# A change to a kernel

A Trainium2 kernel in Tile. Each change is traced through the code before it is run; then its result is given, and at the end why.

## The kernel

This version passes the check below. Parts that the changes do not touch are left out, as marked.

~~~python
from contextlib import ExitStack
import concourse.bass as bass
import concourse.tile as tile
from concourse import mybir
from concourse.masks import make_identity
from concourse._compat import with_exitstack
F32 = mybir.dt.float32
BF = mybir.dt.bfloat16
I32 = mybir.dt.int32
AF = mybir.ActivationFunctionType
ALU = mybir.AluOpType
AX = mybir.AxisListType
# ... lines 13 to 20 left out
def general_path(
# ... lines 22 to 31 left out
    edge_w: bass.AP,
    edge_b: bass.AP,
    out: bass.AP,
):
    nc = tc.nc
    P = 128
    N, D = x.shape
    E, A = edge_attr.shape
    L, R = weights.shape[:2]
    NT = (N + P - 1) // P
    NP = NT * P
    K = R * NP
    HI = K // P
# ... lines 45 to 49 left out
    A1 = A + 1
    W = A + 3
# ... lines 52 to 54 left out
    const = ctx.enter_context(tc.tile_pool(name="const", bufs=1))
# ... lines 56 to 69 left out
    ident_b = const.tile([P, P], BF, name="ident_b")
# ... lines 71 to 80 left out
    before = const.tile([P, P], F32, name="before")
    nc.vector.tensor_scalar(before, rel, 0.0, None, op0=ALU.is_gt)
    after = const.tile([P, P], F32, name="after")
    nc.vector.tensor_scalar(after, rel, 0.0, None, op0=ALU.is_lt)
# ... lines 85 to 90 left out
    ew_sb = const.tile([A1, D], F32, name="ew_sb")
    nc.scalar.dma_start(ew_sb[:A, :], edge_w)
    nc.scalar.dma_start(ew_sb[A:A1, :], edge_b[None, :])
# ... lines 94 to 103 left out
    GA = 8
    with tc.tile_pool(name="keys", bufs=1) as keys, tc.tile_pool(name="hot", bufs=3) as hot, \
            tc.tile_pool(name="hist", bufs=1, space=PSUM) as hist_p:
# ... lines 107 to 111 left out
        for c0 in range(0, width, 2048):
            c1 = min(width, c0 + 2048)
            zeroed.append(nc.sync.dma_start(flat[:, c0:c1], zero[:, :c1 - c0]))
# ... lines 115 to 131 left out
        lo = keys.tile([EP, ET], BF, name="lo")
        nc.vector.tensor_copy(lo, lo_i)
        hi = keys.tile([EP, ET], BF, name="hi")
# ... lines 135 to 141 left out
        iota_b = keys.tile([P, HI if HI > P else P], BF, name="iota_b")
        nc.gpsimd.iota(iota_b, pattern=[[1, iota_b.shape[1]]], base=0, channel_multiplier=0,
                       allow_small_or_imprecise_dtypes=True)
        before_b = keys.tile([P, P], BF, name="before_b")
        nc.vector.tensor_copy(before_b, before)
        def one_hots(t0, g):
            oh_lo = hot.tile([EP, GA, P], BF, name="oh_lo")
            nc.vector.tensor_tensor(oh_lo[:, :g], iota_b[:EP, None, :P].to_broadcast([EP, g, P]),
                                    lo[:, t0:t0 + g, None].to_broadcast([EP, g, P]), op=ALU.is_equal)
            oh_hi = hot.tile([EP, GA, HI], BF, name="oh_hi")
            nc.vector.tensor_tensor(oh_hi[:, :g], iota_b[:EP, None, :HI].to_broadcast([EP, g, HI]),
                                    hi[:, t0:t0 + g, None].to_broadcast([EP, g, HI]), op=ALU.is_equal)
# ... lines 154 to 171 left out
        while step < HI:
# ... lines 173 to 176 left out
        nc.tensor.matmul(first_p, before, count, start=True, stop=False)
        nc.tensor.matmul(first_p, ones, cur, start=False, stop=True)
        first = keys.tile([P, HI], F32, name="first")
        nc.vector.tensor_copy(first, first_p)
        used_p = hist_p.tile([P, HI], F32, name="used_p")
        nc.tensor.matmul(used_p, ident, first, start=True, stop=False, skip_group_check=True)
# ... lines 183 to 185 left out
        with tc.tile_pool(name="rank", bufs=3) as rank, \
                tc.tile_pool(name="rank_p", bufs=2, space=PSUM) as rank_p:
            for t0 in range(0, ET, GA):
                g = min(GA, ET - t0)
                rec = rank.tile([EP, GA, W], F32, name="rec", bufs=4)
                nc.sync.dma_start(rec[:, :g, :A],
                                  edge_attr.rearrange("(p t) a -> p t a", p=EP)[:, t0:t0 + g, :])
                nc.scalar.activation(rec[:, :g, A:], meta[:, t0:t0 + g, :], AF.Copy)
                oh_lo, oh_hi = one_hots(t0, g)
                for h0 in range(0, g, 4):
                    h = min(4, g - h0)
                    row_p = rank_p.tile([P, 4, P], F32, name="row_p")
                    for i in range(h):
                        c = t0 + h0 + i
                        nc.tensor.matmul(row_p[:, i, :EP], lo[:, c:c + 1].to_broadcast([EP, P]),
# ... lines 201 to 204 left out
                    same = rank.tile([EP, 4, P], BF, name="same")
                    nc.vector.tensor_tensor(
                        same[:, :h, :EP], row_p[:EP, :h, :EP],
                        lo[:, t0 + h0:t0 + h0 + h, None].to_broadcast([EP, h, EP]), op=ALU.is_equal)
                    nc.vector.tensor_mul(same[:, :h, :EP], same[:, :h, :EP],
                                         before_b[:EP, None, :EP].to_broadcast([EP, h, EP]))
                    for i0 in range(0, h, 2):
                        n = min(2, h - i0)
                        at_p = rank_p.tile([EP, 2, HI], F32, name="at_p")
                        for i in range(i0, i0 + n):
# ... lines 215 to 217 left out
                            nc.tensor.matmul(used_p, oh_lo[:, j, :], oh_hi[:, j, :], start=False,
                                             stop=(t0 + j == ET - 1), skip_group_check=True)
# ... lines 220 to 228 left out
                for i in range(g):
# ... lines 230 to 234 left out
                    puts.append(put)
    with tc.tile_pool(name="prep1", bufs=1) as prep1, tc.tile_pool(name="prep", bufs=3) as prep, \
            tc.tile_pool(name="prep_p", bufs=2, space=PSUM) as prep_p:
# ... lines 238 to 270 left out
        done = prep1.tile([P, 1], F32, name="done")
        nc.vector.tensor_scalar(done, row_f, 0.0, None, op0=ALU.is_gt)
        for c0 in range(0, T, 200):
            c1 = min(T, c0 + 200)
            to_p = prep_p.tile([P, 200, 2], F32, name="to_p")
            for t0 in range(c0, c1, 4):
                h = min(4, c1 - t0)
                oh = prep.tile([P, 4, P], F32, name="oh_seg")
                nc.vector.tensor_tensor(oh[:, :h], iota_f[:, None, :].to_broadcast([P, h, P]),
                                        seg[:, t0:t0 + h, None].to_broadcast([P, h, P]), op=ALU.is_equal)
# ... lines 281 to 288 left out
            nc.vector.tensor_scalar(row_i[:, c0:c1], row_s[:, :c1 - c0], done, nowhere,
# ... lines 290 to 292 left out
    edge = ctx.enter_context(tc.tile_pool(name="edge", bufs=3))
# ... lines 294 to 297 left out
    def edge_phase(l, x_rows, readers):
        with tc.tile_pool(name=f"edge_p{l}", bufs=3, space=PSUM) as edge_p:
            last, puts = None, []
            for t0 in range(0, T, 2):
                if t0 % GA == 0:
                    g = min(GA, T - t0)
                    at = edge.tile([A1, GA, P], F32, name="at", bufs=2)
                    nc.sync.dma_start(at[:, :g, :].rearrange("a g p -> a (g p)"),
                                      attr_t[:, t0 * P:(t0 + g) * P])
                xs = edge.tile([P, 2, D], F32, name="xs", bufs=2)
                ew_p = edge_p.tile([P, 2, D], F32, name="ew_p")
                for i in range(2):
# ... lines 310 to 313 left out
                    nc.tensor.matmul(ew_p[:, i, :], at[:, t % GA, :], ew_sb, start=True, stop=True)
                oh = edge.tile([P, 2, P], F32, name="oh")
                nc.vector.tensor_tensor(oh, iota_f[:, None, :].to_broadcast([P, 2, P]),
                                        seg[:, t0:t0 + 2, None].to_broadcast([P, 2, P]), op=ALU.is_equal)
# ... lines 318 to 322 left out
                for i in range(2):
                    if last is None:
# ... lines 325 to 331 left out
                for i in range(2):
# ... lines 333 to 338 left out
                    puts.append(put)
# ... lines 340 to 345 left out
    def node_phase(l, w_sb, x_in, x_out, puts):
        loads = []
        rows = sums.rearrange("(r c p) d -> c p r d", r=R, p=P)
        with tc.tile_pool(name=f"node_p{l}", bufs=2, space=PSUM) as node_p:
            for c in range(NT):
                n = P if c < NT - 1 else NLAST
                h = node.tile([P, R, D], F32, name="h", bufs=2)
                loads.append(nc.sync.dma_start(h, rows[c]))
                after_all(loads[-1], puts)
                hs = node.tile([P, R, D], F32, name="hs")
                nc.vector.tensor_mul(hs, h, inv[:, c::NT, None].to_broadcast([P, R, D]))
# ... lines 357 to 370 left out
                if x_out is not None:
# ... lines 372 to 380 left out
                nc.scalar.activation(std, mv[:, 1:2], AF.Sqrt, bias=eps)
# ... lines 382 to 393 left out
def ordered_path(ctx, tc, x, attr_laid, A, weights, roots, biases, edge_w, edge_b, out, src, src_i, seg, place_i, consts, x_root,
                 first_rows, nodes, meta, flag, keep, filled, ready_ats):
    nc = tc.nc
    P = 128
    N, D = x.shape
    E = src.shape[0]
    L, R = weights.shape[:2]
# ... lines 401 to 403 left out
    U = T // 2
    assert OCT * A == P
# ... lines 406 to 413 left out
    order, _, _, least, most = schedule(N, E, 1, 0)
    reach = []
    for u, (lo, hi) in enumerate(zip(least, most)):
        if u < order[0]:
            reach.append((ASIDE + lo, ASIDE + hi))
        elif lo // RING == hi // RING:
            reach.append((lo % RING, hi % RING))
        else:
            reach.append((0, RING - 1))
# ... lines 423 to 426 left out
    oh_all = [dram.tile([P, 4 * WK], BF, name=f"oh_all{q}") for q in range(-(-U // 2))]
# ... lines 428 to 430 left out
    early_pool = only.enter_context(tc.tile_pool(name="first", bufs=1, side="right"))
    ew_sb, bias, seed = staged(x_root)
    blank = early_pool.tile([P, D + 2], F32, name="blank")
# ... lines 434 to 436 left out
    zero, eps, full_ones = filled
    def zero_acc(n0, n1):
        nc.scalar.activation(acc[:, :, :, n0:n1], zero[:, :, None, None].to_broadcast([P, DC + 1, R, n1 - n0]), AF.Copy)
# ... lines 440 to 443 left out
    def zero_rows():
        for rows_of in x_mid:
            nc.sync.dma_start(rows_of[N - P:N, :], x_all[:, NT - 1, :])
    src_r = big.tile(list(src_i.shape), I32, name="src_r")
# ... lines 448 to 450 left out
    edge = ctx.enter_context(tc.tile_pool(name="edge", bufs=2))
# ... lines 452 to 456 left out
    r_pool = ctx.enter_context(tc.tile_pool(name="r_p", bufs=1, space=PSUM))
    def load_x(c0):
        n = min(6, NT - 1 - c0)
        if n > 0:
            nc.scalar.dma_start(x_all[:, c0:c0 + n, :], x[c0 * P:(c0 + n) * P, :].rearrange("(c p) d -> p c d", p=P))
        if c0 + 6 >= NT - 1:
            last = N - (NT - 1) * P
            nc.scalar.dma_start(x_all[:last, NT - 1, :], x[N - last:, :])
    def load_root(l):
        r_sb = wpool.tile([P, DC, D], F32, name="r_sb")
        nc.sync.dma_start(r_sb, roots[l].rearrange("(c p) e -> p c e", p=P))
        b_sb = wpool.tile([P, D], F32, name="b_sb")
        nc.sync.dma_start(b_sb, biases[l:l + 1, :].to_broadcast([P, D]))
        return r_sb, b_sb
    def load_at(g):
        if g in ready_ats:
            return ready_ats.pop(g)
        at = early_pool.tile([P, GROUP // 2, P], F32, name="at", bufs=2)
# ... lines 475 to 483 stand in the diff
    class_f = early_pool.tile([P, zt], F32, name="class_f")
    rank = early_pool.tile([P, zt], BF, name="rank")
    aside = early_pool.tile([P, 3 * SETTLE], F32, name="aside")
    slot_f = early_pool.tile([P, 3 * SETTLE], F32, name="slot_f")
    over_f = early_pool.tile([P, 3 * SETTLE], F32, name="over_f")
    iota_c = early_pool.tile([P, classes], BF, name="iota_c")
    before = early_pool.tile([P, P], BF, name="before")
    total = early_pool.tile([P, 4, classes], BF, name="total")
    hots, seats = {}, {}
    taken_by = schedule(N, E, 1, 0)[1]
    sort_at = [SORT_AT + 1]
    while len(sort_at) <= -(-zt // 3):
        sort_at.append(min(p for p in range(sort_at[-1] + SORT_EVERY, U)
                           if not any(s <= p <= s + 4 for s in taken_by)))
    it_is = [0]
    def sort_begin():
        mine = src_i[:, :zt]
        nc.gpsimd.iota(iota_c, pattern=[[1, classes]], base=0, channel_multiplier=0, allow_small_or_imprecise_dtypes=True)
# ... lines 502 to 512 left out
    def sort_clear(j, n):
        t0, t1 = classes * j // n, classes * (j + 1) // n
        nc.sync.dma_start(table[t0 * P:t1 * P, :].rearrange("(t p) w -> p t w", p=P)[FILLED:],
                          blank[FILLED:, None, :].to_broadcast([P - FILLED, t1 - t0, D + 2]))
# ... lines 517 to 520 left out
    def sort_hot(g):
        hots[g] = early_pool.tile([P, 3, classes], BF, name="sort_hot")
        nc.vector.tensor_copy(total[:, 0], total[:, 3])
        for i, t in enumerate(tiles_in(g)):
            nc.vector.tensor_scalar(hots[g][:, i], iota_c, class_f[:, t:t + 1], None, op0=ALU.is_equal)
            nc.vector.tensor_add(total[:, i + 1], total[:, i], hots[g][:, i])
    def sort_count(g):
# ... lines 528 to 531 left out
        nc.tensor.matmul(flat, full_ones, total[:, :n].rearrange("p t w -> p (t w)"), start=False, stop=True)
# ... lines 533 to 545 left out
    def sort_end():
        most_p = o_pool.tile([P, 2, D], F32, name="o_p")
        crowd = early_pool.tile([P, 3], F32, name="crowd")
        nc.vector.tensor_reduce(crowd[:, 0:1], rank, AX.X, ALU.max)
        nc.tensor.transpose(most_p[:1, 0, :P], crowd[:, 0:1], ident)
        nc.tensor.matmul(most_p[:1, 1, :classes], full_ones[:, 0:1], total[:, len(tiles_in(-(-zt // 3) - 1))],
# ... lines 552 to 567 left out
        if it in sort_at[:-1]:
# ... lines 569 to 573 left out
    def find_rows(k):
        mine = src_i[:, 2 * order[0]:2 * (order[0] + EARLY)]
        to, of, here, back = ((src_r, src_i, N - P, N), (src_e, mine, N - 2 * P, N - P))[k // 4]
# ... lines 577 to 583 left out
    def load_came():
        e = 2 * P * order[0]
        nc.sync.dma_start(came_i.rearrange("p t e -> p (t e)"),
                          src[e:e + 2 * EARLY * P][None, :].to_broadcast([P, 2 * EARLY * P]))
# ... lines 588 to 600 left out
    def open_late():
# ... lines 602 to 604 left out
        ident_b = late_pool.tile([P, P], BF, name="ident_b")
        nc.vector.tensor_copy(ident_b, ident)
    def layer(l, r_sb, b_sb, ats, early, ready, pools):
        h_pool = pools.enter_context(tc.tile_pool(name="h_p", bufs=2, space=PSUM))
        ew_pool = pools.enter_context(tc.tile_pool(name="ew_p", bufs=OCT // 2, space=PSUM))
        share = 2 if l > 0 else 1
        order, starts, moved, _, _ = schedule(N, E, share, l)
        steps = len(order)
        fetched = [u for u in order if u < ZU]
        nth = {u: g for g, u in enumerate(fetched)}
# ... lines 615 to 622 left out
        xs, ew_ps, ohs, h_ps, h_ss, o_ps, rs = {}, {}, {}, {}, {}, {}, {}
        x0s, mvs, oh_bs, t_ss, places = {}, {}, {}, {}, []
        r_next, ats_next, early_next = (None, None), {}, {}
        at_qs, wide = {}, {}
        seen, h_bank, hot, waiting, summed = [0], {}, {}, [], {}
        (ew_ss, oh_ls, zone), ready_next = ready, ({}, {}, {})
        def first_of(p, n):
            return p == 0 or order[p - 1] // n != order[p] // n
        def opens(u):
            p = order.index(u)
            return p == 0 or span_of[order[p - 1]] != span_of[u]
        def closes(u):
            p = order.index(u)
            return p == steps - 1 or span_of[order[p + 1]] != span_of[u]
        def gather(u):
            if u >= ZU:
                return
            p = order.index(u)
            if p < (EARLY if l else FIRST):
                xs[u // 2] = early[u // 2]
            else:
                if first_of(p, 2):
# ... lines 645 to 666 left out
        def pairs_of(q):
            return range((tiles_of(q) + 1) // 2)
        def tiles_of(q):
            return lots[q - ZU // 2][2] if 2 * q >= ZU else 2 * min(2, U - 2 * q)
        def rows_of(u, i):
            return xs[u // 2][:, u % 2, i, :]
        def load_ew(q, into=None):
# ... lines 674 to 683 left out
            n = len(pairs_of(q))
            into = ew_ss if into is None else into
            into[q] = late_pool.tile([P, 2, 2, D], F32, name="ew_s", bufs=3)
            nc.sync.dma_start(into[q][:, :n].rearrange("p k i d -> p (k i d)"), ew_all[q][:, :n * 2 * D])
        def load_oh(q, into=None):
# ... lines 689 to 691 left out
            into = oh_ls if into is None else into
            into[q] = late_pool.tile([P, 4, WK], BF, name="oh_l", bufs=3)
            nc.sync.dma_start(into[q][:, :n].rearrange("p t w -> p (t w)"), oh_all[q][:, :n * WK])
        def keep_ew(q):
            n = len(pairs_of(q))
            if 2 * q < Z:
                there = early_pool.tile([P, 2, 2, D + 2], F32, name="keep", bufs=KEEP)
                nc.scalar.activation(there[:, :, :, :D], ew_ps[q], AF.Copy)
# ... lines 700 to 702 left out
            ew_s = early_pool.tile([P, 2, 2, D + 2], F32, name="keep", bufs=KEEP).rearrange("p k i w -> p (k i w)")
            ew_s = ew_s[:, :4 * D].rearrange("p (k i d) -> p k i d", k=2, i=2)
            nc.scalar.activation(ew_s[:, :n], ew_ps[q][:, :n], AF.Copy)
            nc.sync.dma_start(ew_all[q][:, :n * 2 * D], ew_s[:, :n].rearrange("p k i d -> p (k i d)"))
        def seed_ew(q):
            n = len(pairs_of(q))
            ew_ps[q] = ew_pool.tile([P, 2, 2, D], F32, name="ew_p")
            if 2 * q >= ZU:
                row_in = zone[q].bitcast(BF).rearrange("p k i w -> p (k i) w")
                for i in range(tiles_of(q)):
                    nc.tensor.matmul(ew_ps[q][:, 0].rearrange("p i d -> p (i d)")[:, i * P:(i + 1) * P],
                                     row_in[:, i, 2 * D + 3:2 * D + 4].to_broadcast([P, P]), ident_b,
                                     start=(i == 0), stop=(i == tiles_of(q) - 1), skip_group_check=True)
                return
            if l > 0:
                nc.scalar.activation(ew_ps[q][:, :n], ew_ss[q][:, :n], AF.Copy)
                return
            if len(ew_ps) > OCT // 2:
                nc.scalar.activation(ew_ps[q][:, :n], seed[:, None, None, :].to_broadcast([P, n, 2, D]), AF.Copy)
        def choose(q):
            n = tiles_of(q)
            hot[q] = late_pool.tile([P, 4, P], F32, name="hot", bufs=2)
            nc.vector.tensor_scalar(hot[q][:, :n].rearrange("p i e -> p (i e)"),
                                    ew_ps[q][:, 0].rearrange("p i d -> p (i d)")[:, :n * P],
                                    node_i[:, 0:1], None, op0=ALU.is_equal)
        def expand(q):
            _, b, n = lots[q - ZU // 2]
# ... lines 730 to 748 stand in the diff
                early_next[u // 2] = room(rooms)[:, :, :, :D]
            gather_pair(nc, early_next[u // 2], x_mid[l][:N, :], src_e, u, order[0], hold=hold_early)
        def complete(q):
            for k in pairs_of(q):
                rest = (r_pool if k else o_pool).tile([P, 2, D], F32, name="r_p" if k else "o_p")
                for i in range(2):
                    nc.tensor.matmul(rest[:, i, :], came[:, 4 * q + 2 * k + i - 2 * order[0], :], x_all[:, 1, :],
                                     start=True, stop=True)
                nc.vector.tensor_add(xs[q][:, k], rest, xs[q][:, k])
        def weigh(q, pairs=None):
            pairs = pairs_of(q) if pairs is None else pairs
            n = 1 if tiles_of(q) == 1 else 2
            there = xs[q][:, pairs.start:pairs.stop, :n]
            nc.vector.tensor_mul(there, ew_ps[q][:, pairs.start:pairs.stop, :n], there)
            nc.scalar.activation(there, there, AF.Relu)
        def weigh_last(q, k):
            for i in range(2):
                there = xs[q][:, k, i, :]
                nc.vector.tensor_mul(there, ew_ps[q][:, k, i, :], there)
                nc.scalar.activation(there, there, AF.Relu)
        def one_hot(q):
# ... lines 770 to 775 left out
            for i in reversed(range(n)):
                at = zone[q][:, i // 2, i % 2, D:D + 1] if q in zone else seg[:, 4 * q + i:4 * q + i + 1]
                nc.vector.tensor_scalar(hots_of[:, i, :].rearrange("p (a b) -> p a b", a=4), iota_w[:, :, :P // 4], at, None,
                                        op0=ALU.is_equal)
            if l == 0:
                oh_bs[q] = early_pool.tile([P, 4, WK], BF, name="oh_b", bufs=3)
# ... lines 782 to 786 left out
        def reduce(u):
# ... lines 788 to 790 left out
            first = opens(u) and part == 0
            if first:
# ... lines 793 to 797 left out
            if turned(span, last):
                for i in range(n):
                    t = u % 2 * 2 + i
                    if l == 0 and u // 2 in wide:
                        summed[u, i] = nc.tensor.matmul(h_p[:w, :D + 1], ohs[u // 2][:, t, :], wide[u // 2][:, u % 2, i, :],
                                         start=(i == 0 and first), stop=(i == n - 1 and closes(u)), skip_group_check=True)
                        continue
                    summed[u, i] = nc.tensor.matmul(h_p[:w, :D], ohs[u // 2][:, t, :], rows_of(u, i),
                                     start=(i == 0 and first), stop=(i == n - 1 and closes(u)), skip_group_check=True)
                    if l == 0:
                        summed[u, i] = nc.tensor.matmul(h_p[:w, D:D + 1], oh_bs[u // 2][:, t, :], full_ones[:, 0:1],
                                         start=False, stop=(i == n - 1 and closes(u)), skip_group_check=True)
                return
            for i in range(n):
                for d in range(CH):
                    summed[u, i] = nc.tensor.matmul(h_p[:, d * w:(d + 1) * w],
                                     rows_of(u, i)[:, d * P:(d + 1) * P] if d < DC else full_ones,
                                     (ohs if d < DC else oh_bs)[u // 2][:, u % 2 * 2 + i, :],
                                     start=(i == 0 and d == 0 and first), stop=(i == n - 1 and closes(u)), skip_group_check=True)
# ... lines 817 to 821 left out
        def turn(span):
# ... lines 823 to 825 left out
            if l == 0:
                nc.tensor.matmul(h_ps[span][:, DC * WK:(DC + 1) * WK], h_ss[span][:WK, D:D + 1].to_broadcast([WK, P]),
                                 ident[:WK, :WK], start=True, stop=True)
        def add(span):
# ... lines 830 to 835 left out
            if u < Z:
                _, alone = nc.values_load_multi_w_load_instructions(
                    place_i[0:1, u:u + 1], engines=[mybir.EngineType.DVE], min_val=0,
                    max_val=ASIDE + 2 * P - 1, skip_runtime_bounds_check_because="it is a place in acc")
                at_place = alone[0]
            else:
                if places[:1] != [u // 8]:
                    u0 = u // 8 * 8
                    _, loaded = nc.values_load_multi_w_load_instructions(
                        place_i[0:1, u0:min(u0 + 8, U)], engines=[mybir.EngineType.DVE], min_val=0,
                        max_val=ASIDE + 2 * P - 1, skip_runtime_bounds_check_because="it is a place in acc")
                    places[:] = [u // 8, *loaded]
                at_place = places[1 + u % 8]
            place = nc.s_assert_within(at_place, *reach[u],
                                       skip_runtime_bounds_check_because="it is a place in acc")
# ... lines 851 to 862 left out
        def root_keep(c):
            nc.vector.tensor_add(x_root[:, at_root[c], :], rs[c][:, 1, :], b_sb)
        def parts_of(c):
            return ((0,), (1, 2)) if c != 1 else ((0,), (1,), (2,))
        def node_mul(c, part):
# ... lines 868 to 871 left out
            for j, r in enumerate(parts_of(c)[part]):
# ... lines 873 to 885 left out
        def clear(slot):
            nc.scalar.activation(acc[:, :CH, :, slot:slot + P],
                                 zero[:, :, None, None].to_broadcast([P, CH, R, P]), AF.Copy)
            if slot == 0:
                nc.scalar.activation(acc[:, :CH, :, RING:ASIDE], zero[:, :, None, None].to_broadcast([P, CH, R, WIN]),
                                     AF.Copy)
        def node_end(c, part):
# ... lines 893 to 897 left out
            root = x_root[:n, at_root[c], :]
            for j, r in enumerate(parts_of(c)[part]):
# ... lines 900 to 911 left out
        def deviate(c):
            n = min(P, N - c * P)
            nc.scalar.activation(mvs[c][:n, 2:3], mvs[c][:n, 1:2], AF.Sqrt, bias=eps[:n])
        def norm(c):
# ... lines 916 to 919 left out
            nc.scalar.activation(x_all[:n, c, :], x_all[:n, c, :], AF.Identity, bias=mv[:n, 0:1], scale=mv[:n, 1:2])
# ... lines 921 to 927 left out
        node_at = {s: c for c, s in enumerate(starts)}
# ... lines 929 to 932 left out
        at_root = {c: (j + 2 * FIRST) % roots_in for j, c in enumerate(turns_of)}
        root_at = {}
        for j, c in enumerate(turns_of):
            step = max(3 + int((steps - 110) * (1 - (1 - j / NT) ** 0.5)), max(root_at, default=-1) + 6)
            if j >= roots_in:
                step = max(step, starts[turns_of[j - roots_in]] + 5)
            assert step + 8 <= starts[c]
            root_at[step] = c
        if l > 0:
            for p, u in enumerate(order):
                if u >= ZU:
                    _, b, n = lots[u // 2 - ZU // 2]
                    assert all(p - WEIGH - 1 < starts[c] for c in range(b, b + n)), (u, p)
        x_at = {(5 * c - 16 if c else -4): c for c in range(0, NT - 1, 6)}
        given_at = {}
        if l == L - 1:
            used = {c: s + 1 for s, c in root_at.items()}
            used[1] = max(used[1], EARLY + 1)
            for p, u in enumerate(order):
                if u >= ZU:
                    _, b, n = lots[u // 2 - ZU // 2]
                    used.update((c, max(used[c], p - WEIGH)) for c in range(b, b + n))
            for c in turns_of:
# ... lines 956 to 961 stand in the diff
                return order[it + k] if 0 <= it + k < steps else None
            if l < L - 1 and 0 <= it + soon - steps < EARLY:
                gather_early(it + soon - steps)
            if l == 0:
                find_step(it)
            if l > 0 and pair(LOAD_OH) is not None and first_of(it + LOAD_OH, 2) and pair(LOAD_OH) < ZU:
# ... lines 968 to 975 stand in the diff
                zero_rows()
            if l == 0 and it in zero_at:
                zero_acc(*zero_at[it])
            if l == 0:
                sort_step(it)
            if l == 0 and it in x_at:
                load_x(x_at[it])
            if it == 10:
                nc.sync.dma_start(w_sb, weights[l].rearrange("r (c p) e -> p (r c) e", p=P))
            if l == L - 1 and it + 3 in given_at:
                load_x0(given_at[it + 3])
            if l == L - 1 and it in given_at:
                c = given_at[it]
                nc.vector.tensor_add(x_all[:, c, :], x_all[:, c, :], x0s[c])
            if l < L - 1 and it == max(max(root_at) + 8, steps - 40):
                r_next = load_root(l + 1)
            if pair(0) is not None:
                reduce(pair(0))
            if l < L - 1 and it == steps:
                if l == 0:
                    open_late()
                for q in dict.fromkeys(u // 2 for u in order_of(N, E, l + 1)[:2 * READY]):
                    load_ew(q, ready_next[0])
                    load_oh(q, ready_next[1])
            if pair(AHEAD) is not None:
# ... lines 1001 to 1009 stand in the diff
                turn(span)
            if it - 6 in root_at:
                root_keep(root_at[it - 6])
            if it == moved:
                move()
            if it - 2 == moved:
                clear(P)
            if it in next_at:
                node_end(next_at[it], 0)
            if it in over_at:
                node_end(over_at[it], 1)
                if over_at[it] == 1:
                    node_end(1, 2)
                clear(slot_of(over_at[it]))
            if it + 1 in node_at and slot_of(node_at[it + 1]) == 0:
                wrap()
            for span in add_at.get(it, ()):
                add(span)
            if pair(WEIGH) is not None and first_of(it + WEIGH, 2):
                if pair(WEIGH) // 2 != order[-1] // 2:
                    weigh(pair(WEIGH) // 2)
            if pair(WEIGH) is not None and pair(WEIGH) // 2 == order[-1] // 2:
                k = pair(WEIGH) % 2
                if pair(WEIGH) == order[-1]:
                    weigh_last(pair(WEIGH) // 2, k)
                else:
                    weigh(pair(WEIGH) // 2, range(k, k + 1))
            if l > 0 and it + WEIGH + 2 < EARLY and pair(WEIGH + 2) is not None and first_of(it + WEIGH + 2, 2):
# ... lines 1038 to 1045 stand in the diff
                root_turn(root_at[it])
            if it - 2 in root_at:
                root_turned(root_at[it - 2])
            if it - 3 in root_at:
                root_mul(root_at[it - 3])
            if it in node_at:
                node_mul(node_at[it], 0)
            if it in next_at:
                node_mul(next_at[it], 1)
                if next_at[it] == 1:
                    node_mul(1, 2)
            if it - 1 in over_at and l == L - 1:
                deviate(over_at[it - 1])
            if it - 3 in over_at and l == L - 1:
                norm(over_at[it - 3])
            if pair(2) is not None and first_of(it + 2, 2) and pair(2) // 2 != order[-1] // 2:
                one_hot(pair(2) // 2)
            if pair(3) is not None and first_of(it + 3, 2) and pair(3) // 2 == order[-1] // 2:
                one_hot(pair(3) // 2)
# ... lines 1065 to 1075 left out
ROOTS = 21
GROUP = 8
ROWS = 8
OCT = 4
PARTS = 3
# ... lines 1081 to 1095 left out
ZONE_AT = 114
ZONE_SPACE = 7.1
# ... lines 1098 to 1106 left out
WEIGH = 2
ASTRAY = 1024
def zone_of(N, E):
    P = 128
    U = -(-E // (2 * P))
    node = lambda e: N * min(1.0, e / E) ** 2
    v = 2
    while v < U and node(2 * P * (v + 2)) * (1 + 6 / (2 * P * (v + 2)) ** 0.5) + 2 <= P:
# ... lines 1115 to 1117 left out
    P = 128
    return -(-int(E * (P / N) ** 0.5 + ASTRAY / 2) // (4 * P)) * 2
def first_pairs(N, E):
    P = 128
    return int((E * (2 * P / N) ** 0.5 - ASTRAY / 2) / (4 * P)) * 2
def first_zone(N, E):
    return -(-E // (2 * 128 * GROUP)) * GROUP
# ... lines 1125 to 1127 left out
def zone_pairs(N, E):
    ZU = first_zone(N, E)
    return [(ZU + 2 * j, ZU + 2 * j + (n + 1) // 2) for j, (_, _, n) in enumerate(lots_of(N))]
def places_of(N, E):
    K = first_pairs(N, E)
    quads = [K + ZONE_AT + int(ZONE_SPACE * j) for j in range(zone_of(N, E) // 2)]
    lots = [K + LOT_AT + int(LOT_SPACE * j + LOT_MORE * j * j) for j in range(len(lots_of(N)))]
    return [w + w % 2 for w in quads], [w + w % 2 for w in lots], K + MIDDLE_AT
def spans_of(N, E):
    P = 128
    U = -(-E // (2 * P))
    K = first_pairs(N, E)
    Z = zone_of(N, E)
    last = last_pairs(N, E)
    quads, lots, middle = places_of(N, E)
    stops = {K, last, last + 5, middle, *quads, *lots}
    node = lambda e: N * min(1.0, e / E) ** 2
    spans, u = [(v, v + 2) for v in range(0, Z, 2)], Z
    while u < U:
        v = u + 1
        while v < U and v not in stops:
# ... lines 1149 to 1152 left out
        spans.append((u, v))
# ... lines 1154 to 1160 left out
def order_of(N, E, l):
    U = -(-E // 256)
    K = first_pairs(N, E)
# ... lines 1164 to 1166 left out
    order = list(range(K, U)) + list(range(K - 1, last - 1, -1))
    where = lambda w: order.index(min(u for u in opening if u >= w))
    quads, lots, middle = places_of(N, E)
    if l == 0:
        for w, u in zip(quads, range(0, Z, 2)):
            at = where(w)
            order[at:at] = (u, u + 1)
    else:
        for w, (u, v) in zip(lots, zone_pairs(N, E)):
            at = where(w)
            order[at:at] = range(u, v)
    at = where(middle)
    order[at:at] = range(last - 1, Z - 1, -1)
    return order
def stages(N, E, share, l):
    order = order_of(N, E, l)
    last = last_pairs(N, E)
    at = {u: p for p, u in enumerate(order)}
    spans = sorted(spans_in(N, E, l), key=lambda s: min(at[s[0]], at[s[1] - 1]))
    opens = [min(at[u], at[v - 1]) for u, v in spans]
    closes = [max(at[u], at[v - 1]) for u, v in spans]
    taken, turns, added, banks = {}, {}, {}, {}
    groups, n = [], 0
    while n < len(spans):
        m = n + 1
        while m < min(n + share, len(spans)) and closes[m] - closes[m - 1] <= 4:
            m += 1
        groups.append(range(n, m))
        n = m
    for k, group in enumerate(groups):
        done = closes[group[-1]]
        late = k + 2 < len(groups)
        some = any(turned(spans[n], last) for n in group)
        by = min(opens[groups[k + 2][0]] - 1, done + (4 if some else 3)) if late else 0
        if spans[group[-1]][1] == -(-E // 256):
            by = 0
        by = max(by, done + 1 + some)
        for j, n in enumerate(group):
# ... lines 1205 to 1207 left out
            if turned(s, last):
                turns[s] = max(done + 1, by - 1)
                taken[s] = max(done + 1, turns[s] - 1)
            elif late and j < len(group) - 1:
                added[s] = max(done + 1, by - 1)
# ... lines 1213 to 1215 left out
def schedule(N, E, share, l):
    P = 128
    U = -(-E // (2 * P))
    NT = -(-N // P)
    K = first_pairs(N, E)
    last = last_pairs(N, E)
    spans = spans_in(N, E, l)
    order = order_of(N, E, l)
    added = {s: p + 1 for s, p in stages(N, E, share, l)[2].items()}
    done = []
    for c in range(NT):
        edges = E * min(1.0, (P * (c + 1) / N) ** 0.5)
        u = U if c == NT - 1 else min(U, -(-int(edges) // (2 * P)) + 4)
        done.append(max(added[s] for s in spans if K <= s[0] < U and (s[0] < u or s[0] == K)))
# ... lines 1230 to 1234 left out
    moved = done[1] + 1
# ... lines 1236 to 1238 left out
    for c in range(2, NT):
        if starts[0] is None and ready <= max(done[c] + 2, step + 4):
            step = starts[0] = max(ready, step + 4)
        apart = 2 if c > NT - QUICK and step == starts[c - 1] else 4
        step = starts[c] = max(done[c] + paces(c, NT), step + apart)
    if starts[0] is None:
        step = starts[0] = max(ready, step + 4)
    starts[1] = max(max(added.values()), step + 4)
    for s in spans:
        u, p = s[0], added[s]
        if u >= U:
            assert p <= starts[0]
        elif u >= K:
            assert all(p <= starts[c] or least[u] >= P * (c + 1) for c in range(2, NT))
            assert p <= moved or least[u] >= 2 * P
            assert all(p < starts[c] or least[u] >= P * c for c in range(8, NT, 8))
            for b in range(RING // P + 1, (most[u] + WIN - 1) // P + 1):
                assert (moved + 2 if b - RING // P == 1 else starts[b - RING // P] + 4) < p
        else:
            assert most[u] <= 2 * P and p <= starts[1] and (p <= starts[0] or u >= last)
    return order, starts, moved, least, most
def room(rooms):
    rooms.append(rooms.pop(0))
    return rooms[-1]
def staged(x_root):
# ... lines 1264 to 1270 stand in the diff
        t = 2 * (u - u0) + i
        got = nc.gpsimd.indirect_dma_start(
            out=xs[:, u % 2, i, :], out_offset=None, in_=x_rows[:, :],
            in_offset=bass.IndirectOffsetOnAxis(ap=src_i[:, t:t + 1], axis=0))
        if hold:
            hold(got, u, i)
        if after:
            after()
@with_exitstack
def kernel_body(ctx, tc, x, src, dst, edge_attr, edge_type, weights, roots, biases, edge_w,
                            edge_b, attr_laid, src_laid, dst_laid, type_laid, out):
    nc = tc.nc
    P = 128
    N, D = x.shape
    E = src.shape[0]
    NT = (N + P - 1) // P
    TC = src_laid.shape[1]
    T = (E + P - 1) // P
    T -= T % -2
    U = T // 2
    assert 3 * WIN <= P
    K = schedule(N, E, 1, 0)[0][0]
    keep = ctx.enter_context(tc.tile_pool(name="keep", bufs=1))
# ... lines 1294 to 1298 left out
    for name, width, value, kind in (("zero_o", 1, 0.0, F32), ("eps", 1, EPS, F32), ("full_ones", P, 1.0, BF)):
        filled.append(keep.tile([P, width], kind, name=name))
# ... lines 1301 to 1309 left out
    place_i = keep.tile([1, U], I32, name="place_i")
    flag = keep.tile([1, 1], I32, name="flag")
    meta = keep.tile([P, 2 * zone_of(N, E), 2], F32, name="meta")
    next_i = keep.tile([P, 1], F32, name="next_i")
    nc.vector.tensor_scalar(next_i, node_i, float(P), None, op0=ALU.add)
    x_root = keep.tile([P, ROOTS, D], F32, name="x_root")
    with tc.tile_pool(name="look", bufs=1) as look, tc.tile_pool(name="look_p", bufs=2, space=PSUM) as look_p, \
            tc.manual_schedule():
        nc.sync.dma_start(src_f, src_laid[:, 2 * K:2 * (K + FIRST)])
        nc.sync.dma_start(src_i, src_laid)
        dst_raw = look.tile([P, TC], I32, name="dst_raw")
        nc.scalar.dma_start(dst_raw, dst_laid)
        typ_raw = look.tile([P, TC], I32, name="typ_raw")
        nc.sync.dma_start(typ_raw, type_laid)
        ready_ats = {}
        for j in range(2):
            there = x_root[:, 2 * FIRST + 2 * j:2 * FIRST + 2 * j + 2, :].rearrange("p i (h e) -> p (i h) e", e=P)
            nc.sync.dma_start(there.rearrange("p q e -> p (q e)"), attr_laid[K // GROUP + j])
            ready_ats[K // GROUP + j] = there
# ... lines 1329 to 1337 stand in the diff
        ends = look.tile([P, 4], F32, name="ends")
        nc.vector.memset(ends, 0.0)
        base_i = look.tile([1, U + 1], I32, name="base_i")
        nc.vector.memset(base_i, 0)
        nc.vector.tensor_scalar(limits, limits, 0.0, float(E), op0=ALU.max, op1=ALU.min)
        nc.vector.scalar_tensor_tensor(limits, limits, N / E ** 2, limits, op0=ALU.mult, op1=ALU.mult)
        first_rows = {}
        for u in schedule(N, E, 1, 0)[0][:FIRST]:
            if u // 2 not in first_rows:
                j = 4 * len(first_rows)
                first_rows[u // 2] = x_root[:, j:j + 4, :].rearrange("p (k i) d -> p k i d", k=2)
            gather_pair(nc, first_rows[u // 2], x, src_f, u, K)
        dst_t = look.tile([P, TC], F32, name="dst_t")
        nc.vector.tensor_copy(dst_t, dst_raw)
        base = look.tile([1, U], F32, name="base")
        nc.vector.tensor_scalar(base, dst_t[0:1, 0:2 * U:2], float(N - 1), 0.0, op0=ALU.min, op1=ALU.max)
        base_g = look.tile([1, U], F32, name="base_g")
        nc.vector.tensor_copy(base_g, base)
        Z, last = zone_of(N, E), last_pairs(N, E)
# ... lines 1357 to 1361 left out
        for u, v in spans_of(N, E)[Z // 2:]:
            if runs and runs[-1][1] == v - u:
                runs[-1][2] += 1
            else:
                runs.append([u, v - u, 1])
        for u, n, k in runs:
            if n > 1:
                there = base_g[:, u:u + n * k].rearrange("p (k n) -> p k n", n=n)
                first = base[:, u:u + n * k].rearrange("p (k n) -> p k n", n=n)[:, :, 0:1]
                nc.vector.tensor_copy(there[:, :, 1:], first.to_broadcast([1, k, n - 1]))
# ... lines 1372 to 1378 left out
        nc.vector.tensor_tensor(off[:, :2 * U].rearrange("p (u i) -> p u i", i=2),
                                dst_t[:, :2 * U].rearrange("p (u i) -> p u i", i=2),
                                base_p[:, :U, None].to_broadcast([P, U, 2]), op=ALU.subtract)
        tiles, rest = divmod(E, P)
# ... lines 1383 to 1395 left out
            nc.vector.scalar_tensor_tensor(beyond, tail, float(1 - nodes), beyond, op0=ALU.add, op1=ALU.max)
        beyond_p = look_p.tile([1, P], F32, name="beyond_p", bufs=1)
        nc.tensor.transpose(beyond_p, beyond, ident)
        worst = look.tile([1, 1], F32, name="worst")
        nc.vector.tensor_reduce(worst, beyond_p, AX.X, ALU.max)
        nc.vector.tensor_tensor(worst, worst, astray, op=ALU.max)
        nc.vector.tensor_scalar(flag, worst, 0.0, None, op0=ALU.is_gt)
        left = look.tile([P, D], F32, name="left")
        is_row = look.tile([P, PARTS], F32, name="is_row")
        part = look.tile([P, D], BF, name="part")
        rows_of = look.tile([P, D], F32, name="rows_of")
        for k in range(PARTS):
            rest_of = left if k else seed
            nc.vector.tensor_scalar(is_row[:, k:k + 1], node_i, float(k), None, op0=ALU.is_equal)
            nc.vector.tensor_copy(part, rest_of)
            if k < PARTS - 1:
                nc.vector.tensor_sub(left, rest_of, part)
            if k:
# ... lines 1414 to 1420 stand in the diff
        nc.vector.tensor_copy(base_i[:, :U], base_g)
        ring_i = look.tile([1, U + 1], I32, name="ring_i")
        nc.vector.tensor_scalar(ring_i, base_i, RING - 1, None, op0=ALU.bitwise_and)
        ring = look.tile([1, U + 1], F32, name="ring")
        nc.vector.tensor_copy(ring, ring_i)
        nc.vector.tensor_scalar(ring[:, :K], base_g[:, :K], float(ASIDE), None, op0=ALU.add)
        nc.vector.tensor_copy(place_i, ring[:, :U])
        nc.vector.scalar_tensor_tensor(seg[:, :2 * U], typ_t[:, :2 * U], float(WIN), off[:, :2 * U],
                                       op0=ALU.mult, op1=ALU.add)
    unordered = nc.values_load(flag[0:1, 0:1], min_val=0, max_val=1)
    with tc.If(unordered == 0):
        ordered_path(tc, x, attr_laid, edge_attr.shape[1], weights, roots, biases, edge_w, edge_b, out, src, src_i, seg, place_i,
                     (ident, ones, iota_w), x_root, first_rows, (node_i, next_i), meta, flag, keep, filled, ready_ats)
    again = nc.values_load(flag[0:1, 0:1], min_val=0, max_val=1)
    with tc.If(again > 0):
        general_path(tc, x, src, dst, edge_attr, edge_type, weights, roots, biases, edge_w, edge_b, out)
_INS = ['x', 'src', 'dst', 'edge_attr_32', 'edge_type_3', 'L0_gnn_weights', 'L0_gnn_roots',
        'L0_gnn_biases', 'L0_gnn_edge_w', 'L0_gnn_edge_b']
def laid_out(inputs):
    import numpy as _np
    P = 128
    attr = _np.asarray(inputs["edge_attr_32"])
    E, A = attr.shape
    U = -(-E // (2 * P))
# ... lines 1445 to 1451 stand in the diff
        a[:E] = inputs[name]
        out[name + "_laid"] = _np.ascontiguousarray(a.reshape(2 * U, P).T)
    return out
def kernel(**inputs):
    import numpy as _np
    import concourse.bacc as _bacc
    import concourse.tile as _tile
    from concourse import mybir as _mybir
    from concourse.bass_utils import run_bass_kernel_spmd as _run
    nc = _bacc.Bacc("TRN2", target_bir_lowering=False, num_devices=1, dynamic_dma_scratch_size=2048)
    arrays, args = {}, []
    for name in _INS:
        a = _np.ascontiguousarray(inputs[name])
        arrays[f"in_{name}_dram"] = a
        args.append(nc.dram_tensor(f"in_{name}_dram", a.shape, _mybir.dt.from_np(a.dtype),
                                   kind="ExternalInput").ap())
    for name, a in laid_out(inputs).items():
        arrays[f"in_{name}_dram"] = a
        args.append(nc.dram_tensor(f"in_{name}_dram", a.shape, _mybir.dt.from_np(a.dtype),
                                   kind="ExternalInput").ap())
    shape = tuple(inputs["x"].shape)
    args.append(nc.dram_tensor("out_0_dram", shape, _mybir.dt.float32, kind="ExternalOutput").ap())
# ... lines 1474 to 1477 left out
~~~

## The check

Each version is built for the chip and then run in the instruction-level simulator with its race detector on. The run must end, and the outputs must be finite and agree with the reference within bounds. A version can fail by a data race, a semaphore race, a deadlock, NaN or inf, wrong values, a read of memory that it has not written, or a refusal by the build. The simulator fills memory that was never written with NaN and refuses most reads of bytes that still belong to an earlier tile. Tile gives a tile its slot at its first write; tiles of one tag take their slots in the order in which the code first writes them, while other ready work may be reordered; a deadlock over slots is found when the kernel is built.

## Change 1, to the kernel above

~~~diff
--- before.py
+++ after.py
@@ -475,9 +475,9 @@
         nc.sync.dma_start(at.rearrange("p q e -> p (q e)"), attr_laid[g])
         return at
     def load_one_at(q):
-        at = early_pool.tile([P, P], F32, name="at_q", bufs=2)
-        j = q % (GROUP // 2)
-        nc.sync.dma_start(at, attr_laid[2 * q // GROUP][:, j * P:(j + 1) * P])
+        at = early_pool.tile([P, 2, P], F32, name="at_q", bufs=3)
+        j, rows = q // 2 % (GROUP // 4), slice(q % 2 * 2 * A, (q % 2 + 1) * 2 * A)
+        nc.sync.dma_start(at[rows].rearrange("p i e -> p (i e)"), attr_laid[2 * q // GROUP][rows, 2 * j * P:2 * (j + 1) * P])
         return at
     zt = 2 * Z
     slot_i = early_pool.tile([P, zt], I32, name="slot_i")
@@ -730,19 +730,21 @@
             for i in range(n):
                 nc.tensor.matmul(ew_ps[q][:, i // 2, i % 2, :], hot[q][:, i, :], x_all[:, b + i, :],
                                  start=(i % 2 == 0), stop=(i % 2 == 1 or i == n - 1), skip_group_check=True)
-        def make_ew(q):
-            n = len(pairs_of(q))
-            at = at_qs[q] if 2 * q < order[0] else ats[2 * q // GROUP][:, q % (GROUP // 2), :]
-            done = seen[0]
-            seen[0] += n
-            for k in range(max(0, min(n, OCT - done))):
-                nc.tensor.matmul(ew_ps[q][:, k].rearrange("p i d -> p (i d)"), full_ones[:PARTS, :],
-                                 bias.rearrange("p i d -> p (i d)"), start=True, stop=False)
-            for k in range(n):
-                half = slice(k * 2 * A, (k + 1) * 2 * A)
-                nc.tensor.matmul(ew_ps[q][:, k].rearrange("p i d -> p (i d)"), at[half, :],
-                                 ew_sb[half].rearrange("p i d -> p (i d)"), start=False, stop=True,
-                                 skip_group_check=done + k >= OCT)
+        def make_ew(quads):
+            for q in quads:
+                n, done = len(pairs_of(q)), seen[0]
+                seen[0] += n
+                for k in range(max(0, min(n, OCT - done))):
+                    nc.tensor.matmul(ew_ps[q][:, k].rearrange("p i d -> p (i d)"), full_ones,
+                                     bias.rearrange("p i d -> p (i d)"), start=True, stop=False)
+            for i in range(2):
+                for q in quads:
+                    j = q // 2 % (GROUP // 4)
+                    at = at_qs[q][:, i, :] if 2 * q < order[0] else ats[2 * q // GROUP][:, 2 * j + i, :]
+                    for k in pairs_of(q):
+                        rows = slice((q % 2 * 2 + k) * A, (q % 2 * 2 + k + 1) * A)
+                        nc.tensor.matmul(ew_ps[q][:, k, i, :], at[rows, :], ew_sb[rows, 0, :], start=False, stop=(i == 1),
+                                         skip_group_check=True)
         def gather_early(p):
             u = order[p]
             if first_of(p, 2):
@@ -956,6 +958,20 @@
                 step = max(used[c], max(given_at, default=0) + 2)
                 assert step <= starts[c] + 2, (c, step, starts[c])
                 given_at[step] = c
+        where = {}
+        for p, u in enumerate(order):
+            where.setdefault(u // 2, p)
+        quads, make_at, seed_at, j = list(where), {}, {}, 0
+        while j < len(quads):
+            both = quads[j:j + 2]
+            if l > 0 or len(both) < 2 or both[0] % 2 == both[1] % 2:
+                both = both[:1]
+            p = where[both[0]]
+            if l == 0:
+                make_at[p - WEIGH - 3 + len(both)] = both
+            for k, q in enumerate(both):
+                seed_at.setdefault(p - WEIGH - 3 + k, []).append(q)
+            j += len(both)
         for it in range(-11, max(starts) + 8):
             it_is[0] = it
             def pair(k):
@@ -968,8 +984,8 @@
                 load_oh(pair(LOAD_OH) // 2)
             if l > 0 and pair(LOAD_EW) is not None and first_of(it + LOAD_EW, 2):
                 load_ew(pair(LOAD_EW) // 2)
-            if l == 0 and pair(7) is not None and pair(7) < order[0] and first_of(it + 7, 2):
-                at_qs[pair(7) // 2] = load_one_at(pair(7) // 2)
+            if l == 0 and pair(8) is not None and pair(8) < order[0] and first_of(it + 8, 2):
+                at_qs[pair(8) // 2] = load_one_at(pair(8) // 2)
             if l == 0 and pair(AHEAD) is not None and pair(AHEAD) >= order[0] and pair(AHEAD) // GROUP not in ats:
                 ats[pair(AHEAD) // GROUP] = load_at(pair(AHEAD) // GROUP)
             if l == 0 and it == 17:
@@ -1001,9 +1017,8 @@
                 gather(pair(AHEAD))
             for span in take_at.get(it, ()):
                 take(span)
-            if pair(WEIGH + 2) is not None and first_of(it + WEIGH + 2, 2):
-                if l == 0:
-                    make_ew(pair(WEIGH + 2) // 2)
+            if it in make_at:
+                make_ew(make_at[it])
             if pair(WEIGH + 1) is not None and first_of(it + WEIGH + 1, 2) and pair(WEIGH + 1) >= ZU:
                 expand(pair(WEIGH + 1) // 2)
             for span in turn_at.get(it, ()):
@@ -1038,8 +1053,8 @@
                 complete(pair(WEIGH + 2) // 2)
             if l == 0 and pair(WEIGH + 1) is not None and first_of(it + WEIGH + 1, 2):
                 keep_ew(pair(WEIGH + 1) // 2)
-            if pair(WEIGH + 3) is not None and first_of(it + WEIGH + 3, 2):
-                seed_ew(pair(WEIGH + 3) // 2)
+            for q in seed_at.get(it, ()):
+                seed_ew(q)
             if pair(WEIGH + 2) is not None and first_of(it + WEIGH + 2, 2) and pair(WEIGH + 2) >= ZU:
                 choose(pair(WEIGH + 2) // 2)
             if it in root_at:
@@ -1264,7 +1279,7 @@
     D = x_root.shape[2]
     first = ROOTS - STAGED
     return (x_root[:, first:first + 2, :],
-            x_root.bitcast(BF)[:PARTS, first + 2, :].rearrange("p (i d) -> p i d", i=2),
+            x_root.bitcast(BF)[:, first + 2, :].rearrange("p (i d) -> p i d", i=2),
             x_root[:, first + 3, :])
 def gather_pair(nc, xs, x_rows, src_i, u, u0=0, after=None, hold=None):
     for i in range(2):
@@ -1329,9 +1344,8 @@
         ew_sb, bias, seed = staged(x_root)
         A = edge_w.shape[0]
         nc.scalar.dma_start(seed, edge_b[None, :].to_broadcast([P, D]))
-        nc.vector.memset(ew_sb, 0.0)
         for j in range(OCT):
-            nc.scalar.dma_start(ew_sb[j * A:(j + 1) * A, j % 2, :], edge_w)
+            nc.scalar.dma_start(ew_sb[j * A:(j + 1) * A, 0, :], edge_w)
         limits = look.tile([1, 2, U], F32, name="limits")
         nc.gpsimd.iota(limits, pattern=[[2 * ASTRAY, 2], [2 * P, U]], base=-ASTRAY, channel_multiplier=0,
                        allow_small_or_imprecise_dtypes=True)
@@ -1414,7 +1428,7 @@
                 nc.vector.scalar_tensor_tensor(rows_of, part, is_row[:, k:k + 1], rows_of, op0=ALU.mult, op1=ALU.add)
             else:
                 nc.vector.tensor_scalar(rows_of, part, is_row[:, k:k + 1], None, op0=ALU.mult)
-        nc.vector.tensor_copy(bias, rows_of[:PARTS, None, :].to_broadcast([PARTS, 2, D]))
+        nc.vector.tensor_copy(bias, rows_of[:, None, :].to_broadcast([P, 2, D]))
         nc.vector.tensor_copy(meta[:, :, 0], dst_t[:, :2 * Z])
         typ_t = look.tile([P, TC], F32, name="typ_t")
         nc.vector.tensor_copy(typ_t, typ_raw)
@@ -1445,7 +1459,7 @@
     G = -(-U // GROUP)
     rows = _np.zeros((G * GROUP * 2 * P, A), attr.dtype)
     rows[:E] = attr
-    laid = rows.reshape(G, GROUP // 2, 2, 2, P, A).transpose(0, 2, 3, 5, 1, 4)
+    laid = rows.reshape(G, GROUP // 4, 2, 2, 2, P, A).transpose(0, 2, 3, 6, 1, 4, 5)
     out = {"attr_laid": _np.ascontiguousarray(laid).reshape(G, OCT * A, GROUP // 2 * P)}
     for name, pad in (("src", 0), ("dst", 0), ("edge_type_3", 1000)):
         a = _np.full(U * 2 * P, pad, _np.asarray(inputs[name]).dtype)
~~~

### Trace

1. The hunks, in order.
- `load_one_at`: tag `at_q` becomes `[P, 2, P]` with bufs 3. The DMA fills 64 partitions and 256 columns.
- `make_ew`: takes a list of quads. The bias matmul contracts over 128 rows. The edge matmuls contract over `A` rows and write `ew_ps[q][:, k, i, :]` in PSUM, with the `i` loop outermost.
- New tables `make_at` and `seed_at` pair up quads.
- The `at_q` load moves from `pair(7)` to `pair(8)`.
- `make_ew` is called from `make_at`.
- `seed_ew` is called from `seed_at`.
- `staged`: `bias` covers all 128 partitions.
- The memset of `ew_sb` is removed, and the four DMAs write slot 0 only.
- The `bias` copy covers 128 partitions.
- The host layout `attr_laid` is rearranged.

2. Sizes. `OCT * A == P` gives A = 32. `ready_ats` views two rows of `x_root` as `(i h)` blocks of P and fills 4·128 columns, so 2·D = 512 and D = 256. `ew_p` is `[P, 2, 2, 256]` fp32, which is 4 KiB or two banks. Index k selects the bank, and index i selects a 1 KiB half of it. With `bufs=OCT // 2` = 2 there are four banks.

3. Layout. The reshape has axes (G, j=2, a=2, b=2, c=2, P, A). The tile in a group is 8j+4a+2b+c, so the quad is 2j+a, the pair is b = k and the tile is c = i. The transpose (0,2,3,6,1,4,5) gives the row (2a+k)·32+attr and the column (2j+i)·128+e.
- The reader uses `rows = (q % 2 * 2 + k) * A`, `j = q // 2 % 2` and block `2 * j + i`.
- For q = 5 the group is 10//8 = 1 and the local quad is 1, so j = 0 and a = 1. The code gives j = 2 % 2 = 0 and rows 64:96 and 96:128. These agree.
- For q = 6, j = 1, and the rows are 0:32 and 32:64.
- `load_one_at` for q = 5 writes rows 64:128 and columns 0:256. `make_ew` reads `at_qs[q][:, i, :]` only at rows 64:128, so the unwritten half is never read.

4. Removed memset. The only printed reader is now `ew_sb[rows, 0, :]`. The four DMAs cover partitions 0:128 of slot 0. Slot 1 stays unwritten, and no printed line reads it.

5. Bias over 128 rows. `rows_of` is first written as `part * is_row[:, 0:1]` on all partitions. `seed` is broadcast to all P partitions, so `part` is finite everywhere. For partitions 3 and above, `is_row` is 0 and the rows are 0. The copy writes all 128 partitions of `bias`, and `full_ones` is `[P, P]` bf16. The sum therefore equals the earlier three-row sum. This matmul uses the full 128-row array.

6. Accumulation bits. The first four bank uses (done + k < 4) get `start=True` over all 512 columns, which sets every bit of the bank. The edge matmuls with `start=False` then add onto each half. Later quads are seeded by ScalarE under `len(ew_ps) > OCT // 2`. The Trainium skill, "PSUM — Partial Sum Buffer", states that ScalarE writes leave the bits alone, so these matmuls add onto the seed.
- For a first couple, `seed_ew` runs with len 1 and then len 2, so neither is seeded. `seen` runs 0, 2, 4, and both quads get bias matmuls.
- The third quad has len 3, is seeded, and has `OCT - done` = 0.
- The two conditions stay in step for full quads.

7. Emission order, with WEIGH = 2 and a couple at positions p and p+2.
- Seeds are emitted at p−5 and p−4, and `make_ew` at p−3. `keep_ew` follows at p−3, later in the loop body, and at p−1. `weigh` follows at p−2 and at p.
- The next couple starts at p+4, with seeds at p−1 and p. The seed at p−1 needs the slot of the first quad, whose last reader `weigh` is at p−2.
- The seed at p needs the slot of the second quad. `weigh` at p stands above `seed_ew` in the body, so it comes first.
- A single quad is seeded at p−5 and made at p−4, as in the old code. For l > 0 every quad is single, so the seed stays at p−5.
- For p = 0 the first seed falls at −5, inside `range(-11, ...)`.
- A single following a couple is seeded at p−1, which is also free. No slot cycle shows for evenly spaced quads.

8. Operands ready at `make_ew`. The second quad's `at_q` is loaded at (p+2)−8 = p−6, ahead of the make at p−3. Loads at p−8, p−6 and p−4 are live together, which three slots hold. The load at p−2 reuses the slot freed at p−3. The growth is 3 KiB against 1 KiB per partition, which is small. The value of `AHEAD` is left out, so the timing of `ats` for a second quad cannot be counted.

9. Legality of the operands. `at[rows]` and `ew_sb[rows]` start on the same partition, one of 0, 32, 64 or 96. The Trainium skill, "TensorE: Matmul & The Clock Gate", lists these four as valid tile positions. Each output is 256 fp32 values inside one bank.

10. Neighbours on TensorE. Take the couple (q even, q+1). For i = 0 the matmuls are row tile 0 to bank (q,0), tile 32 to (q,1), tile 64 to (q+1,0) and tile 96 to (q+1,1). For i = 1 the same four tiles go to the same four banks.
- Do two different row tiles write one bank together? The line `rows = slice((q % 2 * 2 + k) * A, ...)` does not depend on i, so both writes to a bank come from the same row tile.
- The parity test `both[0] % 2 == both[1] % 2` keeps the four tiles of a couple distinct. A single quad uses two tiles on two banks.
- The Trainium skill, "PSUM — Partial Sum Buffer", warns that different row tiles must not write one bank at the same time. Within the edge matmuls no bank sees two tiles.

11. The bias matmul and the edge matmul share a bank with only queue order between them. The bias matmul now holds all 128 rows, including the rows the edge matmul needs, so the two are not disjoint row tiles that run side by side. With three rows the bias matmul would have sat on row tile 0 alone, next to tile 32, 64 or 96 writing the same bank. The widened `full_ones` and `bias` remove that pairing.

12. Reuse of a bank by a later quad. The parity may differ, for instance after a single quad, so another row tile can write the same bank. Between the two writes stand `weigh` on VectorE, which waits for the earlier matmuls, the slot release, and the ScalarE seed, which the later matmul waits for. That chain orders the writes. In a couple, the seeds and the readers touch the banks only through Tile's tracked tiles.

13. Weighing. The layout, the initialisation, the written-bits and the slot order each close on printed lines. The riskiest new access is the 32-row matmul into half a bank of `ew_ps[q][:, k]`. The `rows` line closes it for neighbours within a call, the 128-row bias matmul for the first uses, and the seed chain for reuse. The unprinted `AHEAD` and the SBUF total stay open but show no fault. The version is expected to pass.

Verdict before the run: it passes the check (chance of passing: 66 in 100).

### Result

The version deadlocked.

~~~text
DeadlockException: Deadlock detected!
Tile ew_p_11950 (needed by I-11951, InstActivation from kernel.py::721) is waiting for a slot of tag 'ew_p' (without tag= or offset=, a tile's tag is its name) of pool 'ew_p' (bufs=2); all of that tag's slots are held by ew_p_11836, ew_p_11912.
If the tiles on a line above must be live at the same time, raise bufs= for their tag or give some of them another tag.
  line 1488, in kernel: with _tile.TileContext(nc) as tc:
~~~

## Why change 1 failed

Another version passed the same check. Against the failing version:

~~~diff
--- before.py
+++ after.py
@@ -736,14 +736,14 @@
                 seen[0] += n
                 for k in range(max(0, min(n, OCT - done))):
                     nc.tensor.matmul(ew_ps[q][:, k].rearrange("p i d -> p (i d)"), full_ones,
-                                     bias.rearrange("p i d -> p (i d)"), start=True, stop=False)
+                                     bias.rearrange("p i d -> p (i d)"), start=True, stop=True)
             for i in range(2):
                 for q in quads:
                     j = q // 2 % (GROUP // 4)
                     at = at_qs[q][:, i, :] if 2 * q < order[0] else ats[2 * q // GROUP][:, 2 * j + i, :]
                     for k in pairs_of(q):
                         rows = slice((q % 2 * 2 + k) * A, (q % 2 * 2 + k + 1) * A)
-                        nc.tensor.matmul(ew_ps[q][:, k, i, :], at[rows, :], ew_sb[rows, 0, :], start=False, stop=(i == 1),
+                        nc.tensor.matmul(ew_ps[q][:, k, i, :], at[rows, :], ew_sb[rows, 0, :], start=False, stop=True,
                                          skip_group_check=True)
         def gather_early(p):
             u = order[p]
@@ -964,7 +964,7 @@
         quads, make_at, seed_at, j = list(where), {}, {}, 0
         while j < len(quads):
             both = quads[j:j + 2]
-            if l > 0 or len(both) < 2 or both[0] % 2 == both[1] % 2:
+            if l > 0 or len(both) < 2 or both[0] % 2 == both[1] % 2 or j and where[both[0]] - where[quads[j - 1]] < 2:
                 both = both[:1]
             p = where[both[0]]
             if l == 0:
~~~

The refused instruction is the layer-0 seed, `nc.scalar.activation(ew_ps[q][:, :n], seed...)`. The message gives the rule: `ew_p` has two slots and both are held. A slot is freed after the quad's last reader, `weigh`, emitted two steps before the quad's position.

`seed_at.setdefault(p - WEIGH - 3 + k, ...)` seeds a couple's second quad at p−4. That seed needs the slot of the quad preceding the couple. At position p−2 that quad is weighed at p−4, earlier in the loop body. A one-pair quad sits at p−1 and is weighed at p−3, one step after the seed, so three tiles are live in code order.

The short quad is likely the last of `range(K, U)` with U odd; E is not printed. The message does not name the link that closes the cycle. Likely VectorE work ahead of `weigh` needs ScalarE work behind the seed.

The earlier kernel seeded that quad at (p+2)−5 = p−3, after `weigh`. The repair `where[both[0]] - where[quads[j - 1]] < 2` leaves the quad at p single. The next seeds fall at p−3 and p−2, each after the freeing `weigh`, which cures the fault. The `stop` values that also differ move no first write and no last reader of `ew_p`, so they do not bear on the slots.

On a chip. The build stops while the instructions are being ordered, so no program exists and nothing reaches a chip.

The trace in hindsight. Step 7 visited the right place but closed too narrowly: "No slot cycle shows for evenly spaced quads." Its counts are right for a spacing of two. It assumed that every quad takes two positions in `order` and had no slack to spare, since the second seed and the freeing `weigh` fell in the same step.

The printed code shows short quads. `tiles_of` returns `2 * min(2, U - 2 * q)`, and `order_of` joins `range(K, U)` directly to `range(K - 1, last - 1, -1)`. Rerunning the count with the preceding quad at p−1 gives a seed at p−4 against a release at p−3.

Step 13 dropped the condition and wrongly listed the slot order as closed.

Step 11 claims that a full-array matmul and a following row-tile matmul on one bank are safe. The simulator pass does not settle it for the chip.

To carry over. When a change moves a tile's first write earlier in a pool with few slots, count first write against last reader at every irregular point of the schedule, such as a short tail group or the join of two ranges, and not only at the regular spacing.
